# A change to a kernel

A Trainium2 kernel in raw Bass. Each change is traced through the code before it is run; then its result is given, and at the end why.

## The inputs

The reference program's inputs, by name, type and shape:

~~~text
x: float32 [2, 1024, 256]
ctx_1024: float32 [2, 77, 256]
mask_1x1xSxS2_ik0: int32 [1, 1, 1024, 77]
L0_xattn_Wq: float32 [256, 256]
L0_xattn_bq: float32 [256]
L0_xattn_Wk: float32 [256, 256]
L0_xattn_bk: float32 [256]
L0_xattn_Wv: float32 [256, 256]
L0_xattn_bv: float32 [256]
L0_xattn_Wo: float32 [256, 256]
L0_xattn_bo: float32 [256]
L0_ffn_norm_g: float32 [256]
L0_ffn_norm_b: float32 [256]
L0_ffn_slot_g: float32 [256]
L0_ffn_slot_b: float32 [256]
L0_ffn_scale: float32 [1]
L0_ffn_slot_embeds: float32 [16, 64, 256]
L0_ffn_Wg: float32 [16, 256, 512]
L0_ffn_bg: float32 [16, 512]
L0_ffn_Wu: float32 [16, 256, 512]
L0_ffn_bu: float32 [16, 512]
L0_ffn_Wd: float32 [16, 512, 256]
L0_ffn_bd: float32 [16, 256]
L1_xattn_Wq: float32 [256, 256]
L1_xattn_bq: float32 [256]
L1_xattn_Wkv: float32 [256, 512]
L1_xattn_bkv: float32 [512]
L1_xattn_Wproj: float32 [256, 256]
L1_xattn_bproj: float32 [256]
L1_ffn_P_w: float32 [64, 256]
L1_ffn_U1: float32 [12, 64]
L1_ffn_U2: float32 [12, 64]
L1_ffn_U3: float32 [12, 64]
L1_ffn_W1: float32 [12, 1024, 256]
L1_ffn_W2: float32 [12, 256, 1024]
L1_ffn_b2: float32 [12, 256]
~~~

## The kernel

This version passes the check below. Parts that the changes do not touch are left out, as marked.

~~~python
from contextlib import ExitStack, contextmanager
import concourse.bass as bass
from concourse import mybir
ALU = mybir.AluOpType
ACT = mybir.ActivationFunctionType
AX = mybir.AxisListType
F32 = mybir.dt.float32
BF16 = mybir.dt.bfloat16
I32 = mybir.dt.int32
U32 = mybir.dt.uint32
P = 128
B = 2
N = 1024
D = 256
# ... lines 15 to 24 left out
BANK = 512
# ... lines 26 to 36 left out
E0, SL, F0 = 16, 64, 512
NS = E0 * SL
CS = NS // P
KF = F0 // P
E1, HID = 12, 1024
TOP = 3
LT = (B * N * TOP + E1 * (P - 1)) // P
# ... lines 44 to 46 left out
HH = HID // 2
KQ = KH // 2
RING = 4
DIGIT = 32
AR = 4
GR = 3
QUAD = 4
EP = 32
EARLY = 7
# ... lines 56 to 59 left out
def wait(eng, sem, value):
    if isinstance(value, int) and value <= 0:
        return
    eng.wait_ge(sem, value)
def before(j, s, n, slots=2):
    return (j, s - n) if s >= n else (j - 1, s - n + slots)
def after(j, s, n, slots=2):
# ... lines 67 to 89 left out
def build(nc, t, out):
# ... lines 91 to 93 left out
    h_rows = [nc.dram_tensor(f"h_d{c}", (B * N, HH), F32, kind="Internal").ap() for c in range(2)]
    h_d = [a.rearrange("(i p) h -> i p h", p=P) for a in h_rows]
# ... lines 96 to 99 left out
    def sb(stack, name, shape, dt=F32):
        return stack.enter_context(nc.sbuf_tensor(name, shape, dt))
# ... lines 102 to 119 left out
    with ctx:
        X = sb(ctx, "X", [P, B, NT, D])
        ident = sb(ctx, "ident", [P, P])
        ones = sb(ctx, "ones", [1, P])
# ... lines 124 to 139 left out
        TT = B * NT
# ... lines 141 to 156 left out
        def slot_loads(act):
            act.dma_start(SE[:, :, :], t["m_se"].rearrange("(c p) d -> p c d", p=P)).then_inc(loaded_se, 16)
            for place, n in zip((sgains[:, 0], sgains[:, 1], gains[:, 0], gains[:, 1]), ("m_sg", "m_sb", "m_ng", "m_nb")):
                act.dma_start(place, t[n].partition_broadcast(P)).then_inc(loaded_gains, 16)
            act.dma_start(scl[:, :], t["m_scale"].partition_broadcast(P)).then_inc(loaded_gains, 16)
# ... lines 162 to 184 left out
        def norm_factors(a, n, twice=False):
            var = sem(a + "var")
            inv = sem(a + "inv")
            def begin(dve):
                me, ve, mo, vo = (stats[:, 0:n, i] for i in (1, 2, 4, 5))
                dve.memset(mhalf[:, 0:n], -0.5).then_inc(var, 1)
                dve.tensor_tensor(mean[:, 0:n], me, mo, ALU.add).then_inc(var, 1)
                dve.tensor_tensor(mdif[:, 0:n], me, mo, ALU.subtract).then_inc(var, 1)
                dve.tensor_tensor(veps[:, 0:n], ve, vo, ALU.add).then_inc(var, 1)
# ... lines 194 to 202 left out
                dve.tensor_scalar(veps[:, 0:n], vars_[:, 0:n], scale, offset, ALU.mult, ALU.add).then_inc(var, 1)
# ... lines 204 to 209 left out
        def slot_embeddings():
# ... lines 211 to 228 left out
            def affine(pool):
# ... lines 230 to 234 left out
                pool.tensor_tensor(SE[:, :, :], SE[:, :, :], sgains[:, 1:2, :].to_broadcast([P, CS, D]),
                                   ALU.add).then_inc(se_ready, 1)
# ... lines 237 to 242 left out
            def scalar(act, banks):
                act.wait_ge(se_mm, 1)
                for k in range(KD):
                    act.activation(seT[:, k, :], banks[:, k, :], ACT.Copy).then_inc(seT_ready, 1)
                act.wait_ge(seT_ready, KD)
            return vector, tensor, scalar, affine
        def attention(a, layer, masked, first=False, prefetch=None):
            _, Wk, Wv, Wq, Wo, bkc, bqc, bvr = att[layer]
            st = ExitStack()
            with st:
# ... lines 253 to 284 left out
                with nc.Block() as block:
                    @block.sync
                    def _(sp):
                        if first:
                            later_loads = input_loads(sp)
                        sp.dma_start(bob[:, :], t[a + "bo"].partition_broadcast(P)).then_inc(bob_ld, 16)
# ... lines 291 to 322 left out
                    def _(dve):
                        if first:
                            dve.memset(ones[:, :], 1.0).then_inc(ones_ready, 1)
# ... lines 326 to 333 left out
                        for m in range(KD):
                            dve.tensor_scalar(kT[:, m, :], psA[:, m, 0:B * S2], bkc[:, m:m + 1], SCALE,
                                              ALU.add, ALU.mult).then_inc(kv_sb, 1)
# ... lines 337 to 350 left out
                        if masked:
# ... lines 352 to 355 left out
                            dve.tensor_scalar(cap[:, :, :], cap[:, :, :], NEG, None, ALU.add).then_inc(cap_step, 1)
# ... lines 357 to 400 left out
                with nc.Block() as block:
# ... lines 402 to 411 left out
                    def _(dve):
# ... lines 413 to 455 left out
                        def residual(j, s, u):
                            dve.wait_ge(y_mm, u + 1)
                            dve.wait_ge(xb_ready, u + 1)
                            dve.tensor_tensor(X[:, s, j], psP[:, 1, 0:D], X[:, s, j], ALU.add).then_inc(y_done, 1)
# ... lines 460 to 482 left out
                    def _(pool):
                        pool.wait_ge(bob_ld, 16)
                        with pool.Fori(0, NT) as j:
                            for s in range(B):
                                pool.wait_ge(xn_ready, B * j + s + 1)
                                pool.tensor_tensor(X[:, s, j], X[:, s, j], bob[:, :], ALU.add).then_inc(xb_ready, 1)
                    @block.scalar
                    def _(act):
# ... lines 491 to 495 left out
                        def queries(j, s, u):
                            act.wait_ge(q_mm, u + 1)
                            wait(act, s_mm, NG * (u - 1))
                            for m in range(KD):
                                ins = act.activation(qT[:, s, m, :], psA[:, 1, m * P:(m + 1) * P], ACT.Identity,
                                                     bias=bqc[:, m:m + 1])
# ... lines 502 to 507 left out
                        def probs_T(j, s, u, g):
# ... lines 509 to 512 left out
                            act.activation(pT[:, s, full[0]:full[-1] + 1, :].rearrange("p c n -> p (c n)"),
                                           psP[:, g % 2 if g < 2 else 1, 0:len(full) * P], ACT.Copy).then_inc(pT_ready, 1)
                            for c in cs:
                                if CHR[c] < P:
                                    act.activation(pT[0:CHR[c], s, c, :],
                                                   psP[0:CHR[c], 1, (c - cs[0]) * P:(c - cs[0] + 1) * P],
                                                   ACT.Copy).then_inc(pT_ready, 1)
# ... lines 520 to 644 left out
        def soft_mixture():
            st = ExitStack()
            with st:
                L = sb(st, "m_L", [P, B, NT, NS])
                nmax = sb(st, "m_nmax", [P, B, NT])
                slT = sb(st, "m_slT", [P, KD, B, NS])
                wg = sb(st, "m_wg", [P, RING, KD, F0])
# ... lines 652 to 658 stand in the diff
                wg_ld = [sem(f"m_wg_ld{i}") for i in range(RING)]
                b_ld = sem("m_b_ld")
                begin, end, power = norm_factors("m_", TT, twice=True)
                def load_expert(sp, e, s):
# ... lines 663 to 669 stand in the diff
                    rest = slT[:, 1].rearrange("p b n -> p (b n)")
                    tn, xw = (rest[:, i * B * D:(i + 1) * B * D].rearrange("p (b d) -> p b d", b=B) for i in range(2))
# ... lines 672 to 674 left out
                    psT = ps(pre, "m_psT", [P, B, BANK])
# ... lines 676 to 692 left out
                    with nc.Block() as block:
                        @block.sync
                        def _(sp):
                            sp.dma_start(bgu[:, 0], t["m_bgT"]).then_inc(b_ld, 16)
                            sp.dma_start(bgu[:, 1], t["m_buT"]).then_inc(b_ld, 16)
                            for e in range(RING):
# ... lines 699 to 739 left out
                        def _(pool):
                            gain = Chain(pool, xl_step, B)
                            def affine(j, s, u):
# ... lines 743 to 746 left out
                                pool.tensor_tensor(xw[:, s], tn[:, s], gains[:, 1, :], ALU.add).then_inc(xl_ready, 1)
# ... lines 748 to 793 left out
                        def _(act):
                            def input_T(j, s, u):
# ... lines 796 to 799 left out
                                act.activation(XL[:, s, j, 0:D], xw[:, s, :], ACT.Copy).then_inc(xl_copy, 1)
                            def logits(j, s, u):
                                act.wait_ge(l_mm, u + 1)
                                act.activation(L[:, s, j, :], psL[:, s, :], ACT.Copy).then_inc(l_copy, 1)
# ... lines 804 to 811 left out
                            for b in range(B):
                                act.wait_ge(cb_mm, b + 1)
                                act.activation(cb[:, b, :], psL[:, 0, :], ACT.Copy).then_inc(cb_ready, 1)
                            act.wait_ge(cb_ready, B)
                mid = ExitStack()
                with mid:
# ... lines 818 to 827 left out
                    with nc.Block() as block:
# ... lines 829 to 853 left out
                        def _(act):
# ... lines 855 to 857 left out
                            for b in range(B):
# ... lines 859 to 868 left out
                                for k in range(KD):
                                    act.wait_ge(sl_mm, KD * b + k + 1)
                                    act.activation(slT[:, k, b, :].rearrange("p (h n) -> p h n", n=BANK),
                                                   acc[:, 2 * k:2 * k + 2, :], ACT.Copy).then_inc(slT_ready, 1)
# ... lines 873 to 899 left out
                with post:
# ... lines 901 to 905 left out
                    h_ready = sem("m_h_ready")
                    eo_mm = sem("m_eo_mm")
                    eo_ready = sem("m_eo_ready")
                    eo_moved = [sem(f"m_eo_moved{i}") for i in range(2)]
                    with exps:
                        TOK = B * SL
                        gt = sb(exps, "m_gt", [P, 2, KF, TOK])
                        up = sb(exps, "m_up", [P, 2, KF, TOK])
                        eo = sb(exps, "m_eo", [P, 2, D])
                        psG = ps(exps, "m_psG", [P, 2, 2, KF * TOK])
                        psE = ps(exps, "m_psE", [P, 2, BANK])
                        with nc.Block() as block:
                            def experts(eng, body):
                                for s in range(RING):
                                    body(s, 0, s)
                                with eng.Fori(1, E0 // RING - 1) as q:
                                    for s in range(RING):
                                        body(RING * q + s, q, s)
                                for s in range(RING):
                                    body(E0 - RING + s, E0 // RING - 1, s)
# ... lines 926 to 932 stand in the diff
                                        fetch(RING * q + s, q, s)
                            @block.tensor
                            def _(pe):
                                def gate_up(e, q, s):
                                    pe.wait_ge(wg_ld[s], 64 * q + 64)
                                    wait(pe, gu_read, 2 * (e - 1))
                                    for i, w in enumerate((wg, wu)):
                                        for f in range(KF):
                                            for k in range(KD):
                                                mm = pe.matmul(psG[:, s % 2, i, f * TOK:(f + 1) * TOK],
# ... lines 943 to 946 left out
                                def down(e, q, s):
# ... lines 948 to 957 stand in the diff
                                    down(e, q, s)
                                gate_up(0, 0, 0)
                                experts(pe, body)
                            @block.vector
                            def _(dve):
                                def biases(e, s):
                                    for i, dst in enumerate((gt, up)):
                                        dve.wait_ge(gu_mm, 2 * e + i + 1)
                                        wait(dve, eo_mm, e - 1)
                                        dve.tensor_tensor(
                                            dst[:, s % 2], psG[:, s % 2, i, :].rearrange("p (f n) -> p f n", f=KF),
                                            bgu[:, i, e, :].unsqueeze(2).to_broadcast([P, KF, TOK]), ALU.add
                                            ).then_inc(gu_read, 1)
                                def gated(e, s):
                                    dve.wait_ge(g_act, e + 1)
# ... lines 973 to 1000 stand in the diff
                                    for s in range(2):
                                        e = 2 * j + s
                                        pool.wait_ge(eo_ready, e + 1)
                                        for b in range(B):
                                            pool.dma_start(eos[s * SL:(s + 1) * SL, b, j, :],
                                                           eo[b * SL:(b + 1) * SL, s, :]).then_inc(eo_moved[s], 16)
                                for s in range(2):
                                    pool.wait_ge(eo_moved[s], 32 * (E0 // 2))
                    comb = ExitStack()
                    with comb:
# ... lines 1011 to 1015 left out
                        psY = ps(comb, "m_psY", [P, B, BANK])
# ... lines 1017 to 1023 left out
                        with nc.Block() as block:
                            @block.scalar
                            def _(act):
                                def exponent(j, s, u):
                                    wait(act, ec_mm, u - 1)
                                    wait(act, cy_step, u - 1)
                                    act.activation(ec[:, s, :], L[:, s, j, :], ACT.Exp, bias=nmax[:, s, bass.ds(j, 1)],
# ... lines 1031 to 1037 left out
                            def _(pe):
# ... lines 1039 to 1045 left out
                                def outputs(j, s, u):
                                    pe.wait_ge(ecT_ready, u + 1)
                                    wait(pe, cy_done, u - 1)
                                    for c in range(CS):
                                        mm = pe.matmul(psY[:, s, 0:D], ecT[:, s, c, :], eos[:, s, c, :],
                                                       start=c == 0, stop=c == CS - 1)
                                    mm.then_inc(cy_mm, 1)
# ... lines 1053 to 1059 left out
                            def _(dve):
# ... lines 1061 to 1065 left out
                                def residual(j, s, u):
# ... lines 1067 to 1071 left out
                                    dve.scalar_tensor_tensor(X[:, s, j], psY[:, s, 0:D], rdc[:, s:s + 1], X[:, s, j],
                                                             ALU.mult, ALU.add).then_inc(cy_done, 1)
# ... lines 1074 to 1087 left out
        def top3_mixture(W, W1, W2, w1_ld, w2_ld, load_w1_part):
            st = ExitStack()
            Xf = X[:, :, :, :].rearrange("p b t d -> p (b t) d")
            begin, end, power = norm_factors("f_", TT)
            with st:
# ... lines 1093 to 1096 left out
                late = [W[:, c * WH + EARLY * KD * HH:(c + 1) * WH] for c in range(2)]
                carved = [0]
                def carve(n):
                    carved[0] += n
                    assert carved[0] <= (E1 - EARLY) * KD * HH
                    return late[1][:, carved[0] - n:carved[0]]
# ... lines 1103 to 1111 stand in the diff
                allone = sb(st, "f_allone", [P, P])
                tokid = sb(st, "f_tokid", [P, 2, TT, TOP])
# ... lines 1114 to 1131 left out
                at_row = carve(AR * TOP * P // 2).bitcast(BF16).rearrange("p (a k n) -> p a k n", a=AR, k=TOP)
                at_eq = carve(AR * TOP * LT // 2).bitcast(BF16).rearrange("p (a k n) -> p a k n", a=AR, k=TOP)
                at_tile = carve(AR * TOP * LT).bitcast(BF16).rearrange("p (a k d n) -> p a k d n", a=AR, k=TOP, d=2)
                def over(v):
                    return v.unsqueeze(2).to_broadcast([P, TT, E1])
                def pick(dve, one, r, h):
                    for k in range(TOP):
# ... lines 1139 to 1141 left out
                        one.step(dve.scalar_tensor_tensor(eq, eq, -float(E1),
                                                          iota[:, 0:E1].unsqueeze(1).to_broadcast([P, TT, E1]),
                                                          ALU.mult, ALU.add))
# ... lines 1145 to 1248 left out
                with rt:
# ... lines 1250 to 1255 left out
                    psT = ps(rt, "f_psT", [P, 2, BANK])
# ... lines 1257 to 1277 left out
                    with nc.Block() as block:
                        @block.sync
                        def _(sp):
                            sp.dma_start(Pw[:, :, :], t["f_PwT"].rearrange("(k p) a -> p k a", p=P)).then_inc(ld, 16)
                            sp.dma_start(U[:, :], t["f_UT"]).then_inc(ld, 16)
                            sp.dma_start(iota[:, :], t["c_iota"].partition_broadcast(P)).then_inc(ld, 16)
# ... lines 1284 to 1331 left out
                        def _(act):
# ... lines 1333 to 1337 left out
                            def addresses(j, s, u):
                                act.wait_ge(a_mm, u + 1)
                                wait(act, z_mm, u - 1)
                                act.activation(aT[:, s % 2, :], psA[:, s % 2, 0:P], ACT.Copy).then_inc(a_ready, 1)
# ... lines 1342 to 1391 left out
                SUMS = 2 * TT
                def landed(n, slot, ring):
                    return 16 * len([i for i in range(n) if i % ring == slot])
                main = ExitStack()
                with main:
                    xTk = sb(main, "f_xTk", [P, LT, KD, P])
                    y_part = xTk[:, :, :, :].rearrange("p i k n -> p i (k n)")
                    ring = sb(main, "f_ring", [P, QUAD, HH])
                    po, hg = ring, ring
                    spent = att[1][0][:, :, :, :].rearrange("p w k d -> p (w k d)")
                    hs = spent[:, 0:2 * HH].rearrange("p (s h) -> p s h", s=2)
# ... lines 1403 to 1406 left out
                    last = W[:, 0:TT * TOP * D].rearrange("p (i k d) -> p i k d", k=TOP, d=D)
                    diag = y_part[:, 0:TT // 2 * TOP // 2, :].rearrange("p i (h n) -> p (i h) n", n=P)
# ... lines 1409 to 1420 stand in the diff
                    exp_ready = sem("f1_exp_ready")
                    chosen_ready = sem("f2_chosen_ready")
# ... lines 1423 to 1427 left out
                    list_ready = sem("f2_list_ready")
                    b2_clear = sem("f_b2_clear")
                    b2_ld = sem("f_b2_ld")
# ... lines 1431 to 1433 left out
                    b_mm = sem("f_b_mm")
                    b_done = sem("f_b_done")
# ... lines 1436 to 1438 left out
                    h_mm = sem("f1_h_mm")
                    po_ready = sem("f_po_ready")
                    po_stored = [sem(f"f_po_stored{i}") for i in range(QUAD)]
                    g_ld = [sem(f"f_g_ld{i}") for i in range(GR)]
                    s_step = sem("f_s_step")
                    hs_ready = sem("f_hs_ready")
                    hs_stored = [sem(f"f_hs_stored{i}") for i in range(2)]
# ... lines 1446 to 1453 left out
                    last_ld = [sem(f"f_last_ld{i}") for i in range(TT // 2)]
                    last_mm = sem("f_last_mm")
# ... lines 1456 to 1467 stand in the diff
                                wait(pool, xT_mm, i - QUAD + 1)
                                fetch(xg[:, i % QUAD, :], xn_d, toks[:, 0, i:i + 1], xg_ld[i % QUAD])
                            def all_products(c):
                                for s in range(QUAD):
# ... lines 1472 to 1483 stand in the diff
                            def hidden(m):
                                wait(pool, hT_mm, m - QUAD + 1)
# ... lines 1486 to 1492 stand in the diff
                            for i in range(LT):
                                tokens(i)
                            pool.wait_ge(list_ready, 1)
# ... lines 1496 to 1506 stand in the diff
                            for u in range(TT, SUMS):
                                for k in range(TOP):
                                    behind.append((u, k))
# ... lines 1510 to 1522 stand in the diff
                                if i >= QUAD:
# ... lines 1524 to 1527 left out
                        def _(pe):
                            def turn_tokens(i):
                                pe.wait_ge(xg_ld[i % QUAD], 16 * (i // QUAD + 1))
                                wait(pe, xT_ready, i - 1)
                                for k in range(KD):
                                    mm = pe.transpose(psT[:, i % 2, k * P:(k + 1) * P],
                                                      xg[:, i % QUAD, k * P:(k + 1) * P], ident[:, :])
                                mm.then_inc(xT_mm, 1)
                            def expand(n):
                                c, i = divmod(n, LT)
                                e = pe.value_load(owner[0:1, 0, i:i + 1], min_val=0, max_val=E1 - 1)
                                if c == 1:
                                    pe.wait_ge(w1_ld[1], e * 16 + 16)
# ... lines 1541 to 1545 left out
                                mm.then_inc(h_mm, 1)
                            def turn_weights():
                                pe.wait_ge(dwb_ready, 1)
                                for q in range(TT * EP // P):
                                    mm = pe.transpose(psD[:, q * P:(q + 1) * P],
                                                      dwb[:, q * P // EP:(q + 1) * P // EP, :].rearrange("p t e -> p (t e)"),
                                                      ident[:, :])
                                mm.then_inc(dwT_mm, 1)
                            def bias(i):
# ... lines 1555 to 1562 stand in the diff
                                wait(pe, hT_ready, m - 1)
                                for k in range(KQ):
# ... lines 1565 to 1567 left out
                            def contract(m):
                                c, i = divmod(m, LT)
# ... lines 1570 to 1576 stand in the diff
                                    mm = pe.matmul(psY[:, m % 2, 0:D], hT[:, m % 2, k, :], W2[c][:, e, k, :],
                                                   start=k == 0, stop=k == KQ - 1)
                                mm.then_inc(y_mm, 1)
                            pe.wait_ge(w1_ld[0], 16 * E1)
                            turn_tokens(0)
                            for i in range(LT):
# ... lines 1583 to 1585 left out
                                if i == COUNT_AT:
                                    count(pe, psN, chosen_ready, count_mm)
                                if i == DWT_AT:
                                    turn_weights()
# ... lines 1590 to 1599 stand in the diff
                                    turn_hidden(m + 1)
                                contract(m)
                            pe.wait_ge(diag_ready, TT // 2 * TOP)
                            for i in range(1, TT, 2):
# ... lines 1604 to 1606 left out
                                for k in range(TOP):
                                    mm = pe.matmul(sum_banks[n % 4][:, 0:D], diag[:, n * TOP + k, :], last[:, i, k, :],
# ... lines 1609 to 1611 left out
                        def _(act):
                            def tokens_T(i):
                                act.wait_ge(xT_mm, i + 1)
                                act.activation(xTk[:, i].rearrange("p k n -> p (k n)"), psT[:, i % 2, 0:KD * P],
                                               ACT.Copy).then_inc(xT_ready, 1)
                            def products(n):
                                act.wait_ge(h_mm, n + 1)
                                wait(act, po_stored[n % QUAD], 16 * (n // QUAD))
                                act.activation(po[:, n % QUAD, :], psH[:, n % 2, :], ACT.Copy).then_inc(po_ready, 1)
# ... lines 1621 to 1625 left out
                            def first_part(i):
                                act.wait_ge(y_mm, i + 1)
                                act.activation(y_part[:, i, :], psY[:, i % 2, 0:D], ACT.Copy).then_inc(ya_ready, 1)
# ... lines 1629 to 1644 left out
                            for m in range(TILES):
# ... lines 1646 to 1650 left out
                                if 0 <= d < TT // 2 * TOP:
                                    i, k = 2 * (d // TOP) + 1, d % TOP
                                    act.wait_ge(yo_ready, DIAG_AT - 2)
                                    act.activation(diag[:, d, :], ident[:, :], ACT.Copy, scale=wt[:, 1, k, i:i + 1]
                                                   ).then_inc(diag_ready, 1)
                            for i in range(TT):
                                act.wait_ge(o_ready, i + 1)
                                act.dma_start(out_tiles[i], Xf[:, i, :]).then_inc(stored, 16)
                            act.wait_ge(stored, 16 * TT)
                        @block.vector
                        def _(dve):
# ... lines 1662 to 1675 left out
                            one.step(dve.tensor_tensor(den[:, :, :], wt[:, :, 0, :], wt[:, :, 1, :], ALU.add))
                            one.step(dve.tensor_tensor(den[:, :, :], den[:, :, :], wt[:, :, 2, :], ALU.add))
# ... lines 1678 to 1682 left out
                            for k in range(TOP):
                                one.step(dve.tensor_tensor(tmp[:, k], hot[:, 1, k], over(wt[:, 2, k, :]), ALU.mult),
                                         hold=False)
                            one.hold()
                            one.step(dve.tensor_tensor(tmp[:, 0], tmp[:, 0], tmp[:, 1], ALU.add))
                            one.step(dve.tensor_tensor(dwb[:, :, 0:E1], tmp[:, 0], tmp[:, 2], ALU.add))
# ... lines 1689 to 1703 stand in the diff
                            sums = Chain(dve, s_step, 2 * SUMS)
                            def combine(u):
                                i = u % TT
                                dve.wait_ge(g_ld[u % GR], 16 * TOP * (u // GR + 1))
                                wait(dve, hs_stored[u % 2], 16 * (u // 2))
                                h = hs[:, u % 2, :]
                                sums.step(dve.tensor_scalar(h, g[u // TT][:, u % GR, 0, :], wt[:, 0, 0, i:i + 1], None, ALU.mult))
                                sums.step(dve.scalar_tensor_tensor(h, g[u // TT][:, u % GR, 1, :], wt[:, 0, 1, i:i + 1], h,
                                                                   ALU.mult, ALU.add))
# ... lines 1713 to 1719 stand in the diff
                                m = LT + i
                                dve.wait_ge(y_mm, m + 1)
                                dve.wait_ge(ya_ready, i + 1)
                                wait(dve, yo_stored[i % QUAD], 16 * (i // QUAD))
                                dve.tensor_tensor(yo[:, i % QUAD, :], psY[:, m % 2, 0:D], y_part[:, i, :], ALU.add
                                                  ).then_inc(yo_ready, 1)
                            def weighted(i, k):
# ... lines 1727 to 1730 left out
                                dve.scalar_tensor_tensor(Xf[:, i, :], last[:, i, k, :], wt[:, 1, k, i:i + 1], Xf[:, i, :],
                                                         ALU.mult, ALU.add).then_inc(o_step if k < TOP - 1 else o_ready, 1)
                            def summed(i):
                                dve.wait_ge(last_mm, i // 2 + 1)
                                dve.tensor_tensor(Xf[:, i, :], sum_banks[i // 2 % 4][:, 0:D], Xf[:, i, :], ALU.add
                                                  ).then_inc(o_ready, 1)
                            for i in range(0, TT, 2):
                                weighted(i, 0)
                                if i >= 2:
                                    summed(i - 1)
                                for k in range(1, TOP):
                                    weighted(i, k)
                            summed(TT - 1)
                        @block.sync
                        def _(sp):
                            def store(n):
                                c, i = divmod(n, LT)
                                sp.wait_ge(po_ready, n + 1)
                                sp.dma_start(p1_d[c][i], po[:, n % QUAD, :]).then_inc(po_stored[n % QUAD], 16)
                            def load_w2(c, e):
                                wait(sp, w2_ld[c], 16 * e)
                                sp.dma_start(W2[c][:, e], t["f_W2T"][e][:, c * KQ:(c + 1) * KQ, :]).then_inc(w2_ld[c], 16)
# ... lines 1753 to 1776 stand in the diff
                            for i in range(TT):
                                s = i % (TT // 2)
# ... lines 1779 to 1787 left out
        w1_ld = [sem(f"f_w1_ld{c}") for c in range(2)]
        w2_ld = [sem(f"f_w2_ld{c}") for c in range(2)]
        def load_w1_part(sp, c, e):
            sp.dma_start(W1[c][:, e], t["f_W1T"][e][:, c * HH:(c + 1) * HH].rearrange("(k p) h -> p k h", p=P)
                         ).then_inc(w1_ld[c], 16)
        def load_w1(sp):
            for c in range(2):
                for e in range(E1 if c == 0 else EARLY):
                    load_w1_part(sp, c, e)
        with stage():
            attention("a1_", 1, False, prefetch=load_w1)
        with stage():
            top3_mixture(W, W1, W2, w1_ld, w2_ld, load_w1_part)
# ... lines 1801 to 1863 left out
~~~

## The check

Each version is built for the chip and then run in the instruction-level simulator with its race detector on. The run must end, and the outputs must be finite and agree with the reference within bounds. A version can fail by a data race, a semaphore race, a deadlock, NaN or inf, wrong values, a read of memory that it has not written, or a refusal by the build. The simulator fills memory that was never written with NaN and refuses most reads of bytes that still belong to an earlier tile.

## Change 1, to the kernel above

~~~diff
--- before.py
+++ after.py
@@ -652,7 +652,7 @@
                 wu = sb(st, "m_wu", [P, RING, KD, F0])
                 wd = sb(st, "m_wd", [P, RING, KF, D])
                 bgu = sb(st, "m_bgu", [P, 2, E0, KF])
-                bdr = sb(st, "m_bdr", [1, RING, D])
+                bdb = sb(st, "m_bdb", [P, RING, D])
                 tok = ExitStack()
                 XL = sb(tok, "m_XL", [P, B, NT, D + 1])
                 cb = sb(tok, "m_cb", [P, B, NS])
@@ -663,7 +663,7 @@
                     sp.dma_start(wg[:, s], t["m_Wg"][e].rearrange("(k p) f -> p k f", p=P)).then_inc(wg_ld[s], 16)
                     sp.dma_start(wu[:, s], t["m_Wu"][e].rearrange("(k p) f -> p k f", p=P)).then_inc(wg_ld[s], 16)
                     sp.dma_start(wd[:, s], t["m_Wd"][e].rearrange("(k p) d -> p k d", p=P)).then_inc(wg_ld[s], 16)
-                    sp.dma_start(bdr[:, s, :], t["m_bd"].rearrange("(a e) d -> a e d", a=1)[:, e, :]).then_inc(wg_ld[s], 16)
+                    sp.dma_start(bdb[:, s, :], t["m_bd"][e].partition_broadcast(P)).then_inc(wg_ld[s], 16)
                 pre = ExitStack()
                 with pre:
                     cm = slT[:, 0]
@@ -926,7 +926,7 @@
                             @block.sync
                             def _(sp):
                                 def fetch(e, q, s):
-                                    sp.wait_ge(eo_mm, e - RING + 1)
+                                    sp.wait_ge(eo_ready, e - RING + 1)
                                     load_expert(sp, e, s)
                                 with sp.Fori(1, E0 // RING) as q:
                                     for s in range(RING):
@@ -948,10 +948,9 @@
                                     pe.wait_ge(h_ready, e + 1)
                                     wait(pe, eo_ready, e - 1)
                                     for f in range(KF):
-                                        pe.matmul(psE[:, s % 2, 0:D], gt[:, s % 2, f, :], wd[:, s, f, :],
-                                                  start=f == 0, stop=False)
-                                    pe.matmul(psE[:, s % 2, 0:D], ones[0:1, 0:TOK], bdr[0:1, s, :], start=False, stop=True
-                                              ).then_inc(eo_mm, 1)
+                                        mm = pe.matmul(psE[:, s % 2, 0:D], gt[:, s % 2, f, :], wd[:, s, f, :],
+                                                       start=f == 0, stop=f == KF - 1)
+                                    mm.then_inc(eo_mm, 1)
                                 def body(e, q, s):
                                     if not (isinstance(e, int) and e == E0 - 1):
                                         gate_up(e + 1, *((q, s + 1) if s + 1 < RING else (q + 1, 0)))
@@ -973,28 +972,26 @@
                                     dve.wait_ge(gu_read, 2 * e + 2)
                                     dve.tensor_tensor(gt[:, s % 2], gt[:, s % 2], up[:, s % 2], ALU.mult
                                                       ).then_inc(h_ready, 1)
+                                def outputs(e, n, s):
+                                    dve.wait_ge(eo_mm, e + 1)
+                                    wait(dve, eo_moved[s % 2], 32 * n)
+                                    dve.tensor_tensor(eo[:, s % 2, :], psE[:, s % 2, 0:D], bdb[:, s, :], ALU.add
+                                                      ).then_inc(eo_ready, 1)
                                 def body(e, q, s):
                                     biases(e, s)
                                     gated(e, s)
+                                    if not (isinstance(e, int) and e == 0):
+                                        n = RING // 2 * q + s // 2
+                                        outputs(e - 1, n if s % 2 else n - 1, (s - 1) % RING)
                                 dve.wait_ge(b_ld, 32)
                                 experts(dve, body)
-                                dve.wait_ge(h_ready, E0)
+                                outputs(E0 - 1, E0 // 2 - 1, RING - 1)
                             @block.scalar
                             def _(act):
-                                def gelu(e, s):
+                                def gelu(e, q, s):
                                     act.wait_ge(gu_read, 2 * e + 1)
                                     act.activation(gt[:, s % 2], gt[:, s % 2], ACT.Gelu).then_inc(g_act, 1)
-                                def outputs(e, n, s):
-                                    act.wait_ge(eo_mm, e + 1)
-                                    wait(act, eo_moved[s % 2], 32 * n)
-                                    act.activation(eo[:, s % 2, :], psE[:, s % 2, 0:D], ACT.Copy).then_inc(eo_ready, 1)
-                                def body(e, q, s):
-                                    gelu(e, s)
-                                    if not (isinstance(e, int) and e == 0):
-                                        n = RING // 2 * q + s // 2
-                                        outputs(e - 1, n if s % 2 else n - 1, s - 1)
-                                experts(act, body)
-                                outputs(E0 - 1, E0 // 2 - 1, RING - 1)
+                                experts(act, gelu)
                             @block.gpsimd
                             def _(pool):
                                 with pool.Fori(0, E0 // 2) as j:
@@ -1103,9 +1100,7 @@
                 Z_flat = carve(R * TT * E1)
                 Z = Z_flat.rearrange("p (r t e) -> p r t e", r=R, t=TT)
                 dwb = Z_flat[:, 0:TT * EP].rearrange("p (t e) -> p t e", e=EP)
-                hot_flat = carve(2 * TOP * TT * E1)
-                hot = hot_flat.rearrange("p (h k t e) -> p h k t e", h=2, k=TOP, t=TT)
-                dwT = hot_flat[:, TOP * TT * E1:TOP * TT * E1 + TT * EP].rearrange("p (q n) -> p q n", n=P)
+                hot = carve(2 * TOP * TT * E1).rearrange("p (h k t e) -> p h k t e", h=2, k=TOP, t=TT)
                 tmp = carve(TOP * TT * E1).rearrange("p (k t e) -> p k t e", k=TOP, t=TT)
                 iota = sb(st, "f_iota", [P, P])
                 below = sb(st, "f_below", [P, P])
@@ -1409,12 +1404,13 @@
                     g = [a[:, 0:GR * TOP * HH].rearrange("p (s k h) -> p s k h", s=GR, k=TOP) for a in late]
                     den = sb(main, "f_den", [P, R, TT])
                     b2 = sb(main, "f_b2", [P, D])
+                    dwT = sb(main, "f_dwT", [P, TT * EP // P, P])
                     psT = ps(main, "f1_psT", [P, 2, BANK])
                     psH = ps(main, "f1_psH", [P, 2, HH])
                     psV = ps(main, "f1_psV", [P, 2, HH])
                     psY = ps(main, "f1_psY", [P, 2, BANK])
                     psN, psF, psD = psV[:, 0, :], psV[:, 1, :], psY[:, 0, :]
-                    psB = psY[:, :, 0:D]
+                    bias_banks = [psT[:, 0, 0:D], psT[:, 1, 0:D], psY[:, 0, 0:D], psY[:, 1, 0:D]]
                     sum_banks = [psT[:, 0, :], psT[:, 1, :], psH[:, 0, :], psH[:, 1, :]]
                     r1_step = sem("f1_r_step")
                     gap_ready = sem("f1_gap_ready")
@@ -1456,12 +1452,11 @@
                     o_step = sem("f_o_step")
                     o_ready = sem("f_o_ready")
                     stored = sem("f_stored")
-                    COUNT_AT, EXP_AT, DWT_AT, MATCH_AT, DIAG_AT = 6, 10, 24, 26, 20
+                    COUNT_AT, EXP_AT, DWT_AT, MATCH_AT, TAIL_AT, SPACE, DIAG_AT = 6, 10, 24, 26, 46, 3, 20
                     with nc.Block() as block:
                         @block.gpsimd
                         def _(pool):
                             def fetch(place, source, index, done):
-                                pool.nop(nofuse=True)
                                 pool.indirect_dma_start(place, None, source, bass.IndirectOffsetOnAxis(ap=index, axis=0)
                                                         ).then_inc(done, 16)
                             def tokens(i):
@@ -1472,12 +1467,9 @@
                                     pool.wait_ge(po_stored[s], landed((c + 1) * LT, s, QUAD))
                             def three(u, k):
                                 c, i = divmod(u, TT)
-                                wait(pool, hs_ready, u - GR + 1)
+                                if k == 0:
+                                    wait(pool, hs_ready, u - GR + 1)
                                 fetch(g[u // TT][:, u % GR, k, :], p1_rows[c], rows[:, k, i:i + 1], g_ld[u % GR])
-                            def store_sum(u):
-                                c, i = divmod(u, TT)
-                                pool.wait_ge(hs_ready, u + 1)
-                                pool.dma_start(h_d[c][i], hs[:, u % 2, :]).then_inc(hs_stored[u % 2], 16)
                             def all_sums(c):
                                 for s in range(2):
                                     pool.wait_ge(hs_stored[s], landed((c + 1) * TT, s, 2))
@@ -1486,7 +1478,6 @@
                                 fetch(hg[:, m % QUAD, :], h_rows[m // LT], toks[:, 1, m % LT:m % LT + 1], hg_ld[m % QUAD])
                             def scatter(i):
                                 pool.wait_ge(yo_ready, i + 1)
-                                pool.nop(nofuse=True)
                                 pool.indirect_dma_start(p2_rows, bass.IndirectOffsetOnAxis(ap=dest[:, i:i + 1], axis=0),
                                                         yo[:, i % QUAD, :], None).then_inc(yo_stored[i % QUAD], 16)
                             pool.memset(b2[:, :], 0.0).then_inc(b2_clear, 1)
@@ -1496,11 +1487,9 @@
                             all_products(0)
                             for u in range(TT):
                                 if u >= GR:
-                                    store_sum(u - GR)
+                                    pool.wait_ge(h_mm, LT + SPACE * u)
                                 for k in range(TOP):
                                     three(u, k)
-                            for u in range(TT - GR, TT):
-                                store_sum(u)
                             all_products(1)
                             all_sums(0)
                             behind = []
@@ -1510,13 +1499,9 @@
                             for m in range(LT):
                                 hidden(m)
                                 for u, k in behind[:1] if m >= QUAD - 1 else []:
-                                    if k == 0 and u - TT >= GR:
-                                        store_sum(u - GR)
                                     three(u, k)
                                     behind.pop(0)
                             assert not behind
-                            for u in range(SUMS - GR, SUMS):
-                                store_sum(u)
                             all_sums(1)
                             for i in range(LT):
                                 hidden(LT + i)
@@ -1555,8 +1540,8 @@
                                 q, r = divmod(i, P // EP)
                                 pe.wait_ge(dwT_ready, 1)
                                 pe.wait_ge(b2_ld, 16 * (P // EP))
-                                wait(pe, b_done, i - 1)
-                                pe.matmul(psB[:, i % 2, :], dwT[r * EP:(r + 1) * EP, q, :], b2[r * EP:(r + 1) * EP, :],
+                                wait(pe, b_done, i - 3)
+                                pe.matmul(bias_banks[i % 4], dwT[r * EP:(r + 1) * EP, q, :], b2[r * EP:(r + 1) * EP, :],
                                           start=True, stop=True).then_inc(b_mm, 1)
                             def turn_hidden(m):
                                 pe.wait_ge(hg_ld[m % QUAD], 16 * (m // QUAD + 1))
@@ -1570,7 +1555,9 @@
                                 e = pe.value_load(owner[0:1, 1, i:i + 1], min_val=0, max_val=E1 - 1)
                                 pe.wait_ge(w2_ld[c], e * 16 + 16)
                                 pe.wait_ge(hT_ready, m + 1)
-                                if m >= 2:
+                                if m < 2:
+                                    pe.wait_ge(b_done, TT)
+                                else:
                                     pe.wait_ge(ya_ready, min(m - 1, LT))
                                     wait(pe, yo_ready, m - 1 - LT)
                                 for k in range(KQ):
@@ -1590,10 +1577,11 @@
                                 j = i - MATCH_AT
                                 if 0 <= j < TT:
                                     add_tokens(pe, j, j % AR, psF, row_ready, tile_ready, at_used, j == 0, j == TT - 1)
-                                    bias(j)
                             pe.wait_ge(w1_ld[1], 16 * EARLY)
                             for i in range(LT):
                                 expand(LT + i)
+                            for i in range(TT):
+                                bias(i)
                             turn_hidden(0)
                             for m in range(TILES):
                                 if m + 1 < TILES:
@@ -1689,15 +1677,11 @@
                             dve.sem_inc(dwb_ready, 1)
                             def bias(i):
                                 dve.wait_ge(b_mm, i + 1)
-                                dve.tensor_tensor(Xf[:, i, :], psB[:, i % 2, :], Xf[:, i, :], ALU.add).then_inc(b_done, 1)
+                                dve.tensor_tensor(Xf[:, i, :], bias_banks[i % 4], Xf[:, i, :], ALU.add).then_inc(b_done, 1)
                             for i in range(TT):
                                 match_tile(dve, i, i % AR, at_used, at_step)
                                 match_row(dve, i, i % AR, at_used, row_ready)
                                 weigh_tile(dve, i, i % AR, at_step, tile_ready)
-                                if i >= 2:
-                                    bias(i - 2)
-                            for i in range(TT - 2, TT):
-                                bias(i)
                             dve.wait_ge(at_used, TT)
                             found_tokens(dve, one, 1, psF)
                             dve.sem_inc(list_ready, 1)
@@ -1713,7 +1697,11 @@
                                 dve.scalar_tensor_tensor(h, g[u // TT][:, u % GR, 2, :], wt[:, 0, 2, i:i + 1], h,
                                                          ALU.mult, ALU.add).then_inc(hs_ready, 1)
                             sums.turn(0)
-                            for u in range(SUMS):
+                            for u in range(TT):
+                                combine(u)
+                            for i in range(TT):
+                                bias(i)
+                            for u in range(TT, SUMS):
                                 combine(u)
                             sums.end()
                             for i in range(LT):
@@ -1753,24 +1741,34 @@
                             sp.wait_ge(b2_clear, 1)
                             for r in range(P // EP):
                                 sp.dma_start(b2[r * EP:r * EP + E1, :], t["f_b2"]).then_inc(b2_ld, 16)
+                            def store_sum(u):
+                                c, i = divmod(u, TT)
+                                sp.wait_ge(hs_ready, u + 1)
+                                sp.dma_start(h_d[c][i], hs[:, u % 2, :]).then_inc(hs_stored[u % 2], 16)
                             for i in range(LT):
                                 store(i)
-                            sp.wait_ge(list_ready, 1)
-                            for e in range(EARLY, E1):
-                                sp.wait_ge(w1_ld[1], 16 * e)
-                                load_w1_part(sp, 1, e)
-                                store(LT + e - EARLY)
-                            for i in range(E1 - EARLY, LT):
+                                e = EARLY + (i - TAIL_AT) // 2
+                                if i >= TAIL_AT and i % 2 == TAIL_AT % 2 and e < E1:
+                                    if e == EARLY:
+                                        sp.wait_ge(list_ready, 1)
+                                    sp.wait_ge(w1_ld[1], 16 * e)
+                                    load_w1_part(sp, 1, e)
+                            summed = 0
+                            for i in range(LT):
                                 store(LT + i)
-                                if i % 6 == 5 and i // 6 < EARLY:
-                                    load_w2(0, i // 6)
-                            sp.wait_ge(hs_ready, TT)
-                            for e in range(EARLY, E1):
-                                load_w2(0, e)
-                            for e in range(EARLY):
-                                load_w2(1, e)
-                            sp.wait_ge(hs_ready, SUMS)
-                            for e in range(EARLY, E1):
+                                if i >= SPACE * summed + 8 and summed < TT:
+                                    store_sum(summed)
+                                    summed += 1
+                                if i in (LT - 16, LT - 8):
+                                    load_w2(0, (i - LT + 16) // 8)
+                            assert summed == TT
+                            for u in range(TT):
+                                if u + 2 < E1:
+                                    load_w2(0, u + 2)
+                                elif u + 2 - E1 < 2:
+                                    load_w2(1, u + 2 - E1)
+                                store_sum(TT + u)
+                            for e in range(2, E1):
                                 load_w2(1, e)
                             for s in range(QUAD):
                                 sp.wait_ge(yo_stored[s], landed(LT, s, QUAD))
~~~

### Trace

1. Hunks in order.
 - `bdr [1,RING,D]` becomes `bdb [P,RING,D]`, loaded by broadcast on `wg_ld[s]`.
 - SP's expert `fetch` waits on `eo_ready` instead of `eo_mm`.
 - The bias matmul leaves `down`; the last `wd` matmul stops the group and raises `eo_mm`.
 - `outputs` moves from ACT to DVE as an add of `psE` and `bdb`; ACT keeps `gelu`.
 - `dwT` leaves the carved `hot` region for its own buffer; `bias_banks` are two `psT` and two `psY` banks.
 - Pool loses its nops and `store_sum`; `three` waits only at k == 0; a wait on `h_mm` paces it.
 - PE and DVE do `bias` later; `contract` waits on `b_done` for m < 2.
 - SP takes `store_sum`, loads the W1 tail earlier, and reorders the W2 loads.

2. `bdb` size. `bdr` took 4*256*4 = 4096 bytes of every partition, since the allocator reserves a small tile on all 128. `bdb` takes the same 4096. The load still brings four DMAs per slot, 64 in all, matching `64 * q + 64`.

3. Does DVE read `bdb` before it lands? DVE never waits on `wg_ld`. PE does, in `gate_up(e)`, before `down(e)` raises `eo_mm`, and `dve.wait_ge(eo_mm, e + 1)` precedes the read. Overwriting slot s for e needs `eo_ready >= e - 3`, so `outputs(e-4)` is done; that also implies `down(e-4)` and hence the reads of `wg`, `wu`, `wd`.

4. Indices of `outputs`. At e=4q+s the work is e-1. For s=1, q=1: e-1=4, n=2, slot 0, correct as 4//2=2. For s=0, q=1: e-1=3, n-1=1, `(s - 1) % RING` = 3, `eo` slot 1, correct. The last call is `outputs(15, 7, 3)`. Each slot gets 32 per pair in `eo_moved`, so `32 * n` is right. Without the modulo, slot -1 would have been taken; it is there.

5. Cycle between DVE and PE in the experts? DVE at body(e) waits `eo_mm >= e`, that is `down(e-1)`. That needs `h_ready >= e` (gated(e-1), earlier on DVE) and `eo_ready >= e-2` (outputs(e-3), earlier). `gate_up(e)` precedes `down(e-1)` on PE and needs `gu_read >= 2(e-1)`, biases(e-2), earlier. PSUM bank e%2 of `psE` is rewritten after `eo_ready >= e-1`, so after outputs(e-2). The add has one PSUM and one SBUF input, which the Trainium skill allows on VectorE. No cycle.

6. `dwT`: [128, 4, 128] F32, 2048 bytes more in `main`. Most tiles of `main` and `st` are left out, so no total can be formed. The move has a purpose: `bias` now runs after the W1 tail overwrites the carved half `late[1]`.

7. Early W1 tail. TT=16 and LT = 7668//128 = 59. Loads at i=46,48,50,52,54 give e=7..11, all five. `list_ready` gates the first; it comes after `at_used >= TT`, raised by PE at i=41 after `turn_weights` at 24, so `dwb` and the at_ arrays are read. SP at store(46) needs `po_ready >= 47`, PE being past 41 by then. No printed DVE step after `list_ready` names a carved array.

8. Bias banks. `bias(i)` uses bank i%4 and waits `b_done >= i-3`, so bias(i-4) has been read. The row tile is r = i%4 as well, so each row tile keeps its own bank; two of these row tiles in one bank, with nothing ordering them, would collide. `psY[:,0]` held `psD`; `dwT_ready` covers its copy. `psT` last held the transposes of tokens 57 and 58, copied by ACT under `xT_ready`; expand reads those copies, but its wait is in left-out lines.

9. Who uses `psT` after the biases? `turn_hidden(0)` follows bias(15), with only `b_done >= 12` known. Its destination lines are left out. `psV [P,2,HH]` fits the four 128-column transposes, and `sum_banks` takes `psT` and `psH` but not `psV` or `psY`, which points to `psV`. `contract(0)` and (1) into `psY` are held by `pe.wait_ge(b_done, TT)`.

10. First-half sums. `assert summed == TT` needs 3*15+8 = 53 <= 58: holds. SP at `store_sum(s)` has seen `po_ready` for LT+3s+8, so `h_mm >= LT+3s` lets Pool issue `three(s)`. The wait `hs_ready >= u-2` needs combine(u-3); combine(u) needs `hs_stored` from store_sum(u-2), issued earlier. No loop. DVE's biases come after combine(15), while PE's biases need only expansions: these end without them.

11. W2 loads. W2[0] e=0,1 go at i=43 and 51, after every c=0 product was read. After the loop `store_sum(15)` has waited `hs_ready >= 16`, so g[0] over experts 7..11 is dead before e=7. W2[1] e=0,1 follow the last store; e>=2 follow `store_sum(31)`, so g[1] is dead.

12. Does SP starve PE now? Before `store_sum(16+u)` SP has loaded W2[0] for experts 0..u+2. That store needs `three(16+u,2)`, popped at m = 3+3u+2, after `hidden(3u+5)` waits `hT_mm >= 3u+2`, i.e. turn_hidden(3u+1), which follows contract(3u-1). So tile 3u-1 must belong to an expert no higher than u+2. At u=2, experts 0..4 must own more than 5 tiles; at u=8, experts 0..10 more than 23 of about 54 to 59. With 6144 picks over 12 experts the average is four to five tiles each, so it holds unless routing is very lopsided. A data-dependent hang exists, but only for extreme routing.

13. `three` at k=1,2 relies on the k=0 wait on the same queue: same condition, issued earlier. The removed nops carried no semaphore; the waits before them remain. `behind` has 48 items and m=3..58 gives 56 places, so `assert not behind` holds.

14. Xf. DVE adds the biases later; PE passes `b_done >= 16` before contract, and the later Xf adds come after `y_mm`, so they are ordered.

15. Forecast: no certain fault on the printed lines. The riskiest new accesses are the `psT` bias banks, with reuse closed by `wait(pe, b_done, i - 3)`, and SP's mixed W2 and sum order, which holds for ordinary routing. The unseen remainder includes 2 KiB of space, the wait in `expand` for ACT's last `psT` copies and the destination of `turn_hidden`. A pass is expected.

Verdict before the run: it passes the check (chance of passing: 73 in 100).

### Result

The version passed the check. It also gave the right result on a Trainium2 chip.

## Why change 1 passed

A near version failed with a data race:

~~~text
PsumBankConflict: PSUM bank conflict (core 0): Activation READ(f1_psH) and the earlier PE WRITE(f1_psH) both use PSUM bank 2, partitions 0-31, and nothing orders them: the earlier instruction is PE instruction #2677 and engine Activation is only synchronized with PE instructions through #2672.
Prior Instruction I-10433 :  PE Matmult wait:S[f_b2_ld]>=64 out=[dt.float32@f1_psH_set:[[1024, 128], [1, 256]]] in=[dt.float32@f_b2_set+16384:[[256, 32], [1, 256]], dt.float32@f_dwT_set+32768:[[512, 32], [1, 128]]] start_tensor_calc=True stop_tensor_calc=True tile_size=(32, 128) tile_position=(64, 0)  update:S[f_b_mm]++1
[cut]
~~~

From that version to this one:

~~~diff
--- before.py
+++ after.py
@@ -1411,4 +1411,5 @@
                     psY = ps(main, "f1_psY", [P, 2, BANK])
                     psN, psF, psD = psV[:, 0, :], psV[:, 1, :], psY[:, 0, :]
+                    bias_banks = [psT[:, 0, 0:D], psT[:, 1, 0:D], psY[:, 0, 0:D], psY[:, 1, 0:D]]
                     sum_banks = [psT[:, 0, :], psT[:, 1, :], psH[:, 0, :], psH[:, 1, :]]
                     r1_step = sem("f1_r_step")
@@ -1541,5 +1542,5 @@
                                 pe.wait_ge(b2_ld, 16 * (P // EP))
                                 wait(pe, b_done, i - 3)
-                                pe.matmul(sum_banks[i % 4][:, 0:D], dwT[r * EP:(r + 1) * EP, q, :], b2[r * EP:(r + 1) * EP, :],
+                                pe.matmul(bias_banks[i % 4], dwT[r * EP:(r + 1) * EP, q, :], b2[r * EP:(r + 1) * EP, :],
                                           start=True, stop=True).then_inc(b_mm, 1)
                             def turn_hidden(m):
@@ -1555,5 +1556,7 @@
                                 pe.wait_ge(w2_ld[c], e * 16 + 16)
                                 pe.wait_ge(hT_ready, m + 1)
-                                if m >= 2:
+                                if m < 2:
+                                    pe.wait_ge(b_done, TT)
+                                else:
                                     pe.wait_ge(ya_ready, min(m - 1, LT))
                                     wait(pe, yo_ready, m - 1 - LT)
@@ -1675,5 +1678,5 @@
                             def bias(i):
                                 dve.wait_ge(b_mm, i + 1)
-                                dve.tensor_tensor(Xf[:, i, :], sum_banks[i % 4][:, 0:D], Xf[:, i, :], ALU.add).then_inc(b_done, 1)
+                                dve.tensor_tensor(Xf[:, i, :], bias_banks[i % 4], Xf[:, i, :], ALU.add).then_inc(b_done, 1)
                             for i in range(TT):
                                 match_tile(dve, i, i % AR, at_used, at_step)
~~~

The easiest break was the choice of PSUM banks for `bias`, moved to follow the last `expand`. In the near version `sum_banks[2]` is `psH[:, 0]`. The printed matmul has `tile_position=(64, 0)` and `f_dwT_set+32768` (64 rows of 512), so it is `bias(2)`. ACT still had a read of `psH` to make in `products`, whose copy waits on `h_mm` and `po_stored`; neither orders it against the bias. No printed wait in `bias` covers that copy; the reader is likely product 116, which is even, as LT is 59. The message names the pair and bank 2.

The rule is from the message and the Trainium skill's PSUM page: two engines on one bank and quadrant must be ordered, whatever the columns.

Here `bias_banks = [psT[:, 0, 0:D], psT[:, 1, 0:D], psY[:, 0, 0:D], psY[:, 1, 0:D]]` leaves `psH` to ACT. `psY[:, 0]` held `psD`; `pe.wait_ge(dwT_ready, 1)` likely covers its copy, whose lines are left out. Reuse among biases is held by `wait(pe, b_done, i - 3)`. Because `contract` also writes `psY`, it gains `pe.wait_ge(b_done, TT)` for m < 2, so DVE has read every bias first. For `psT`, ACT's last token copies must precede the biases; the wait for that would lie in `expand`, partly left out. The clean run is consistent with it.

The trace in hindsight. The forecast was right. Steps 8 and 9 decided it, by tracing the new banks and the `b_done` wait in `contract`. The trace never named the hazard the near version shows: ACT still reading `psH` when biases begin.

Step 10 is false in "PE's biases need only expansions": `bias` also waits on `dwT_ready`, `b2_ld` and, from i = 4, on `b_done >= 1`, which DVE raises after `combine(15)`. Its conclusion of no loop stands.

Steps 8 and 9 rested on left-out lines for the last `psT` copies and the destination of `turn_hidden`, the latter guessed as `psV`. The result settles the space doubt of step 6 and, for this run's data, the W2 order of step 12. Lopsided routing is not run.

To carry over. When matmuls move to a later place in a kernel, list which engine may still be reading each PSUM bank they now write, and find the wait that orders that last read; then check that the bank's next writer waits for the new reader.
